# Transformer block: causal attention, layer norms and softmax-gated low-rank feed-forward

A Trainium2 kernel in raw Bass, and a series of changes to it. Each change is traced through the code, then its result is given.

`program_order` builds one event list, and each engine block walks that list and issues its own share of every event. TensorE fills three PSUM banks for ScalarE, three for VectorE, one for the attention values and one for transposes; `s_act_full`, `s_act_free`, `s_dve_full` and `s_dve_free` count the filling and draining of the first six. For each group of four heads SP copies split high and low parts of the queries and keys into one of `STACKS` pairs `stq` and `stk`. VectorE takes each row's maximum, and a `rows` DMA places it in `stq` beside two rows of -1 in `stk`, so that the score matmul subtracts it. Several names (`o_sb`, `xt`, `xh`, `y`, `avx`, `avt`) are views of other SBUF tensors, and semaphore counts, most of them computed from the list, order reuse across engines.

## The inputs

The reference program's inputs, by name, type and shape:

~~~text
L0_attn_X: float32 [2, 1024, 256]
L0_attn_ln_g: float32 [256]
L0_attn_ln_b: float32 [256]
L0_attn_Wq: float32 [256, 256]
L0_attn_bq: float32 [256]
L0_attn_Wk: float32 [256, 256]
L0_attn_bk: float32 [256]
L0_attn_Wv: float32 [256, 256]
L0_attn_bv: float32 [256]
L0_attn_Wo: float32 [256, 256]
L0_attn_bo: float32 [256]
L0_ffn_U: float32 [8, 256, 64]
L0_ffn_V: float32 [8, 64, 256]
L0_ffn_W1: float32 [256, 256]
L0_ffn_b1: float32 [256]
L0_ffn_W2: float32 [256, 8]
L0_ffn_b2: float32 [8]
~~~

## The kernel

This version passes the check below.

~~~python
from contextlib import ExitStack
import concourse.bass as bass
from concourse import mybir
ALU = mybir.AluOpType
ACT = mybir.ActivationFunctionType
AX = mybir.AxisListType
F32 = mybir.dt.float32
F32R = mybir.dt.float32r
BF16 = mybir.dt.bfloat16
I32 = mybir.dt.int32
P = 128
HEADS = 16
DH = 16
HPG = 4
VW = 32
CHUNK = 512
TPC = CHUNK // P
LN_EPS = 1e-5
MASKED = -1e30
RSQRT_MAGIC = float(0x5F3759DF)
RING = 3
STACKS = 3
PROBS = 3
PARTS = 3
HALF = PARTS * DH
def max_units(tiles):
    units = []
    for t in range(tiles):
        for k0 in range(0, (t + 1) * P, CHUNK):
            w = min(CHUNK, (t + 1) * P - k0)
            n = 4 if w == P else 2 if w == 2 * P else 1
            units += [(t, k0, w, tuple(range(j, j + n)), k0 + w == (t + 1) * P) for j in range(0, HPG, n)]
    return units
def score_steps(tiles):
    return [(c, kt, max(kt * P, c * CHUNK), kt == TPC * (c + 1) - 1)
            for c in range(tiles // TPC) for kt in range(TPC * (c + 1))]
def attention_order(b, groups, tiles, beside):
    units, steps = max_units(tiles), score_steps(tiles)
    U, ST = len(units), len(steps)
    per_chunk = [sum(u[0] // TPC == c for u in units) for c in range(tiles // TPC)]
    starts = [s for s in range(ST) if s == 0 or steps[s][0] != steps[s - 1][0]]
    order, issued, due = [], 0, []
    def issue_max(upto):
        nonlocal issued
        while issued < min(upto, groups * U):
            g, u = divmod(issued, U)
            order.append(("max", b, g, u))
            issued += 1
            c = units[u][0] // TPC
            if u == U - 1 or units[u + 1][0] // TPC != c:
                order.append(("split", b, g, c))
                due.append((issued + 3, g, c))
            while due and issued >= due[0][0]:
                order.append(("rows", b, *due.pop(0)[1:]))
    def target(k):
        first, second = per_chunk[0] + 6, U + 8
        if k < starts[1]:
            return first + (second - first) * k / starts[1]
        return second + (groups * U - second) * (k - starts[1]) / ((groups - 1) * ST - starts[1])
    issue_max(per_chunk[0] + 6)
    for k in range(groups * ST + 1):
        g, s = divmod(k, ST)
        for j in range(HPG):
            if k < groups * ST:
                if j == 0 and s in starts:
                    c = steps[s][0]
                    issue_max(g * U + sum(per_chunk[:c + 1]))
                    while due and (due[0][1], due[0][2]) <= (g, c):
                        order.append(("rows", b, *due.pop(0)[1:]))
                order.append(("score", b, g, s, j))
            issue_max(int(target(k + (j + 1) / HPG)))
            if k >= 2 and steps[(k - 2) % ST][3]:
                pg, pc = (k - 2) // ST, steps[(k - 2) % ST][0]
                if j == 1:
                    order.append(("drain", b, pg, pc))
                if j == 3:
                    order.append(("turn", b, pg, pc))
        if k:
            order.append(("value", b, *divmod(k - 1, ST)))
        order += beside.get(k, [])
    return order + [("drain", b, groups - 1, steps[-1][0]), ("turn", b, groups - 1, steps[-1][0])]
def program_order(batches, groups, tiles, parts):
    C = tiles // TPC
    ks, pairs = range(parts), range(0, tiles, 2)
    def chunk_tiles(c):
        return range(c * TPC, (c + 1) * TPC)
    def begin(b):
        o = []
        for c in range(C):
            o += [("xt", b, c, k) for k in ks]
            o += [("qk", b, m, c, w) for m in ks for w in range(2)]
            o.append(("stack", b, 0, c))
        return o + [("v", b, t) for t in pairs] + [("stack", b, g, c) for g in (1, 2) for c in range(C)]
    order = [("load", 0)] + [("ln1", 0, c) for c in range(C)]
    ST = len(score_steps(tiles))
    for b in range(batches):
        order += begin(b)
        last = (groups - 1) * ST
        beside = {
            last + 6: [("ot", b, 0, k) for k in ks] + [("r1", b, t) for t in pairs if t in chunk_tiles(0)] + [("ln2", b, 0)],
            last + 9: [("x1t", b, 0, k) for k in ks],
            last + 10: [("h", b, 0, k) for k in ks],
            last + 11: [("lg", b, 0)],
            last + 12: [("weigh", b, 0)],
        }
        for g in range(STACKS, groups):
            beside[(g - STACKS + 1) * ST] = [("stack", b, g, c) for c in range(C)]
        order += attention_order(b, groups, tiles, beside)
        order += [("ot", b, 1, k) for k in ks] + [("alpha", b, 0)]
        order += [("r1", b, t) for t in pairs if t in chunk_tiles(1)] + [("ln2", b, 1)]
        order += [("vx", b, 0), ("vx", b, 1), ("avt", b, 0), ("avt", b, 1)]
        order += [("x1t", b, 1, k) for k in ks] + [("h", b, 1, k) for k in ks] + [("lg", b, 1), ("weigh", b, 1)]
        if b + 1 < batches:
            order.append(("load", b + 1))
        order += [("vx", b, 2), ("u", b, 0), ("avt", b, 2), ("vx", b, 3), ("u", b, 1), ("alpha", b, 1)]
        for t in range(4, tiles + 2):
            order += [("vx", b, t)] * (t < tiles) + [("avt", b, t - 1)] * (t <= tiles) + [("u", b, t - 2)]
            if t == 6:
                order.append(("ln3", b, 0))
                order += [("ln1", b + 1, 0)] * (b + 1 < batches)
            if t == tiles - 1:
                order += [("ln1", b + 1, 1)] * (b + 1 < batches)
        order.append(("ln3", b, 1))
    return order
def block_kernel(nc, x, vecs, rows, wq, wk, wv, wo, w1, w2, vt, ut, out):
    NB, S, D = x.shape
    T = S // P
    C = S // CHUNK
    KC = D // P
    E = w2.shape[1]
    ER = vt.shape[1]
    RC = ER // P
    G = HEADS // HPG
    PAIRS = HPG // 2
    units, steps = max_units(T), score_steps(T)
    U, ST = len(units), len(steps)
    order = program_order(NB, G, T, KC)
    x_v = x.rearrange("b (t p) d -> b p t d", p=P)
    out_v = out.rearrange("b (t p) d -> b p t d", p=P)
    with ExitStack() as ctx:
        def sb(name, shape, dt=F32):
            return ctx.enter_context(nc.sbuf_tensor(name, shape, dt))
        def sem(name):
            return ctx.enter_context(nc.semaphore(name))
        w_qk = sb("w_qk", [P, KC, 2, D])
        w_v = sb("w_v", [P, KC, D])
        w_o = sb("w_o", [P, KC, D])
        w_1 = sb("w_1", [P, KC, D])
        w_2 = sb("w_2", [P, KC, E])
        v_t = sb("v_t", [P, KC, ER])
        u_t = sb("u_t", [P, RC, D])
        cols = sb("cols", [P, 5, KC])
        flat = sb("flat", [P, 2 * D + E])
        ident = sb("ident", [P, P])
        ident_b = sb("ident_b", [P, P], BF16)
        mask = sb("mask", [P, P], BF16)
        x_in = sb("x_in", [P, T, D])
        x1 = sb("x1", [P, T, D])
        qk = sb("qk", [P, 2, PARTS, C, KC, CHUNK])
        va = sb("va", [P, T, HEADS, VW])
        stq = [sb(f"stq{i}", [P, C, HPG, CHUNK], F32R) for i in range(STACKS)]
        stk = [sb(f"stk{i}", [P, C, PAIRS, CHUNK], F32R) for i in range(STACKS)]
        pr = [sb(f"pr{i}", [P, HPG, CHUNK]) for i in range(PROBS)]
        mx = sb("mx", [P, 2, 2, HPG, TPC])
        mhl = sb("mhl", [P, 2, 2, HPG, TPC], F32R)
        mrow = sb("mrow", [2 * HPG * TPC, 2, P], F32R)
        av_raw = sb("av_raw", [P, 2, CHUNK])
        rs = sb("rs", [P, TPC, HPG])
        st6 = sb("st6", [P, T, 6])
        mv = sb("mv", [P, T, 2])
        nv = sb("nv", [P, 4, TPC])
        rstd = sb("rstd", [P, T])
        lg = sb("lg", [P, C, TPC, E])
        le = sb("le", [P, C, TPC, E])
        sm = sb("sm", [P, C, TPC])
        alpha = sb("alpha", [P, C, TPC, E])
        qk_flat = qk[:].rearrange("p w r c m s -> p (w r c m s)")
        o_t, x1_t, h_t = (qk_flat[:, i * KC * S:(i + 1) * KC * S].rearrange("p (k s) -> p k s", k=KC) for i in range(3))
        xh, y = (pr[i][:].rearrange("p h (t d) -> p (h t) d", d=D) for i in range(2))
        o_sb = x1
        xt = pr[2][:].rearrange("p (c k) s -> p c k s", c=C)
        avx, avt = pr[2][:, 0:2, :], pr[2][:, 2:4, :]
        ps = ctx.enter_context(nc.psum_tensor("ps", [P, 8, CHUNK], F32))
        values_bank, turn_bank = ps[:, 6, :], ps[:, 7, :]
        s_cols = sem("s_cols")
        s_flat = sem("s_flat")
        s_w = {n: sem(f"s_w_{n}") for n in ("qk", "v", "o", "1", "2", "vt", "ut")}
        s_x = [sem(f"s_x{i}") for i in range(T // 2)]
        s_ident = sem("s_ident")
        s_mask = sem("s_mask")
        s_stack_init = sem("s_stack_init")
        s_ones = sem("s_ones")
        s_bo = sem("s_bo")
        s_dve = sem("s_dve")
        s_xh = sem("s_xh")
        s_act_full = sem("s_act_full")
        s_act_free = sem("s_act_free")
        s_dve_full = sem("s_dve_full")
        s_dve_free = sem("s_dve_free")
        s_high = sem("s_high")
        s_copied = sem("s_copied")
        s_stack = [[sem(f"s_stack{i}_{c}") for c in range(C)] for i in range(STACKS)]
        s_split = sem("s_split")
        s_turned = sem("s_turned")
        s_turn_free = sem("s_turn_free")
        s_rows = [sem(f"s_rows{i}") for i in range(2)]
        s_causal = sem("s_causal")
        s_value = sem("s_value")
        s_drain = sem("s_drain")
        s_x1 = sem("s_x1_done")
        s_logits = sem("s_logits")
        s_weighed = sem("s_weighed")
        s_y = sem("s_y")
        s_out = sem("s_out")
        def count(*kinds):
            return {ev: n + 1 for n, ev in enumerate(e for e in order if e[0] in kinds)}
        n_act = count("xt", "score", "ot", "x1t", "h", "avt")
        n_dve = count("qk", "v", "max", "r1", "lg", "vx", "u")
        n_high = count("qk")
        n_ln1, n_ln2, n_weigh = count("ln1"), count("ln2"), count("weigh")
        n_logits = count("lg")
        n_split, n_rows = count("split"), count("rows")
        n_turn = count("rows", "turn")
        n_value, n_drain = count("value"), count("drain")
        on_diagonal = [s for s, (c, kt, q0, _) in enumerate(steps) if q0 == kt * P]
        n_causal = {ev: n + 1 for n, ev in enumerate(e for e in order if e[0] == "value" and e[3] in on_diagonal)}
        LOADS = 16 * 3
        def act_bank(ev):
            return ps[:, RING + (n_act[ev] - 1) % RING, :]
        def dve_bank(ev):
            return ps[:, (n_dve[ev] - 1) % RING, :]
        def probs(b, g, s):
            return pr[(n_value["value", b, g, s] - 1) % PROBS]
        def stack_of(b, g):
            return (b * G + g) % STACKS
        def last_step(c):
            return [s for s in range(ST) if steps[s][0] == c][-1]
        def span(c):
            return slice(c * CHUNK, (c + 1) * CHUNK)
        def tile(t):
            return slice(t * P, (t + 1) * P)
        block = ctx.enter_context(nc.Block())
        @block.sync
        def _(sp):
            def weight(dst, src, name):
                sp.dma_start(dst, src.rearrange("(k p) n -> p k n", p=P)).then_inc(s_w[name], 16)
            for ev in order:
                kind, b = ev[:2]
                if kind == "load":
                    for i in range(T // 2):
                        if b and i == 0:
                            sp.wait_ge(s_x1, n_ln2["ln2", b - 1, C - 1])
                        sp.dma_start(x_in[:, 2 * i:2 * i + 2, :], x_v[b, :, 2 * i:2 * i + 2, :]).then_inc(s_x[i], 16)
                        if b == 0 and i == 1:
                            sp.dma_start(cols[:], vecs.rearrange("p (v k) -> p v k", v=5)).then_inc(s_cols, 16)
                            weight(w_qk[:, :, 0, :], wq, "qk")
                            weight(w_qk[:, :, 1, :], wk, "qk")
                    if b == 0:
                        sp.dma_start(flat[:], rows.partition_broadcast(P)).then_inc(s_flat, 16)
                        weight(w_v[:], wv, "v")
                if kind == "stack":
                    _, _, g, c = ev
                    sp.wait_ge(s_dve_free, n_dve["qk", b, KC - 1, c, 1])
                    sp.wait_ge(s_copied, n_high["qk", b, KC - 1, c, 1])
                    n = b * G + g
                    if n < STACKS:
                        sp.wait_ge(s_stack_init, 2 * (n + 1))
                    else:
                        sp.wait_ge(s_value, n_value["value", *divmod(n - STACKS, G), ST - 1])
                    loaded = s_stack[stack_of(b, g)][c]
                    sp.dma_start(stk[stack_of(b, g)][0:2 * HALF, c].bitcast(F32),
                                 qk[g * 2 * DH:(g + 1) * 2 * DH, 1, :, c]).then_inc(loaded, 16)
                    for i in range(2):
                        at = (2 * g + i) * DH
                        sp.dma_start(stq[stack_of(b, g)][i * HALF:(i + 1) * HALF, c, 2 * i:2 * i + 2].bitcast(F32),
                                     qk[at:at + DH, 0, :, c]).then_inc(loaded, 16)
                    if n == 0 and c == C - 1:
                        weight(w_o[:], wo, "o")
                        weight(w_1[:], w1, "1")
                        weight(w_2[:], w2, "2")
                        weight(v_t[:], vt, "vt")
                        weight(u_t[:], ut, "ut")
                if kind == "rows":
                    _, _, g, c = ev
                    sp.wait_ge(s_turn_free, n_turn[ev])
                    sp.dma_start(stq[stack_of(b, g)][2 * HALF:2 * HALF + 2, c].bitcast(F32),
                                 mrow[:, c, :].bitcast(F32)).then_inc(s_rows[c], 16)
                if kind == "ln3":
                    c = ev[2]
                    for i in range(c * TPC // 2, (c + 1) * TPC // 2):
                        sp.wait_ge(s_y, b * T + 2 * i + 2)
                        sp.dma_start(out_v[b, :, 2 * i:2 * i + 2, :], y[:, 2 * i:2 * i + 2, :]).then_inc(s_out, 16)
            sp.wait_ge(s_out, NB * 16 * (T // 2))
        @block.gpsimd
        def _(pool):
            pool.memset(ident[:], 0.0).then_inc(s_ident, 1)
            pool.wait_ge(s_ident, 1)
            pool.affine_select(out=ident[:], in_=ident[:], compare_op=ALU.not_equal, fill=1.0, base=0,
                               pattern=[[-1, P]], channel_multiplier=1).then_inc(s_ident, 1)
            pool.memset(ident_b[:], 0.0).then_inc(s_mask, 1)
            pool.memset(mask[:], 0.0).then_inc(s_mask, 1)
            pool.wait_ge(s_mask, 2)
            pool.affine_select(out=ident_b[:], in_=ident_b[:], compare_op=ALU.not_equal, fill=1.0, base=0,
                               pattern=[[-1, P]], channel_multiplier=1).then_inc(s_mask, 1)
            pool.affine_select(out=mask[:], in_=mask[:], compare_op=ALU.is_ge, fill=MASKED, base=0,
                               pattern=[[-1, P]], channel_multiplier=1).then_inc(s_mask, 1)
            pool.memset(va[:, :, :, DH:], 1.0).then_inc(s_ones, 1)
            for ev in order:
                kind, b = ev[:2]
                if kind == "ln1":
                    c = ev[2]
                    pool.wait_ge(s_flat, 16)
                    pool.wait_ge(s_xh, n_ln1[ev])
                    for t in range(c * TPC, (c + 1) * TPC):
                        pool.tensor_tensor(x_in[:, t, :], x_in[:, t, :], flat[:, D:2 * D], ALU.add).then_inc(s_bo, 1)
                if kind == "qk":
                    _, _, m, c, w = ev
                    pool.wait_ge(s_high, n_high[ev])
                    pool.tensor_copy(qk[:, w, 1 + w, c, m], qk[:, w, 0, c, m]).then_inc(s_copied, 1)
                if kind == "value" and ev in n_causal:
                    _, _, g, s = ev
                    q0 = steps[s][2]
                    blk = probs(b, g, s)[:, :, q0 % CHUNK:q0 % CHUNK + P]
                    pool.wait_ge(s_act_free, n_act["score", b, g, s, HPG - 1])
                    pool.affine_select(out=blk, in_=blk, compare_op=ALU.is_ge, fill=0.0, base=0,
                                       pattern=[[0, HPG], [1, P]], channel_multiplier=-1).then_inc(s_causal, 1)
        @block.scalar
        def _(act):
            act.wait_ge(s_cols, 16)
            for ev in order:
                kind, b = ev[:2]
                if kind in ("xt", "ot", "x1t", "h"):
                    _, _, c, k = ev
                    act.wait_ge(s_act_full, n_act[ev])
                    if kind == "xt":
                        ins = nc.scalar.activation(xt[:, c, k, :], act_bank(ev), ACT.Identity,
                                                   scale=cols[:, 0, k:k + 1], bias=cols[:, 1, k:k + 1])
                    elif kind == "h":
                        ins = nc.scalar.activation(h_t[:, k, span(c)], act_bank(ev), ACT.Relu, bias=cols[:, 4, k:k + 1])
                    else:
                        ins = nc.scalar.activation((o_t if kind == "ot" else x1_t)[:, k, span(c)], act_bank(ev), ACT.Copy)
                    ins.then_inc(s_act_free, 1)
                if kind == "qk":
                    _, _, m, c, w = ev
                    act.wait_ge(s_dve_full, n_dve[ev])
                    nc.scalar.activation(qk[:, w, 0, c, m].bitcast(F32R), dve_bank(ev),
                                         ACT.Identity, bias=cols[:, 2 + w, m:m + 1]).then_inc(s_high, 1)
                if kind == "score":
                    _, _, g, s, j = ev
                    c, kt, q0, _ = steps[s]
                    n = n_value["value", b, g, s]
                    if j == 0 and n > PROBS:
                        act.wait_ge(s_value, n - PROBS)
                    if j == 0 and b and g == 0 and s == 0:
                        act.wait_ge(s_out, b * 16 * (T // 2))
                    act.wait_ge(s_act_full, n_act[ev])
                    nc.scalar.activation(probs(b, g, s)[:, j, q0 - c * CHUNK:], act_bank(ev)[:, q0 - c * CHUNK:],
                                         ACT.Exp, scale=DH ** -0.5).then_inc(s_act_free, 1)
                if kind == "drain":
                    _, _, g, c = ev
                    act.wait_ge(s_value, n_value["value", b, g, last_step(c)])
                    n = n_drain[ev]
                    if n > 2:
                        before = [e for e in order if e[0] == "drain"][n - 3]
                        act.wait_ge(s_turned, n_turn["turn", *before[1:]])
                    nc.scalar.activation(av_raw[:, n % 2, :], values_bank, ACT.Copy).then_inc(s_drain, 1)
                if kind == "weigh":
                    c = ev[2]
                    act.wait_ge(s_logits, n_logits["lg", b, c])
                    nc.scalar.activation(le[:, c], lg[:, c], ACT.Exp).then_inc(s_weighed, 1)
                if kind == "avt":
                    t = ev[2]
                    act.wait_ge(s_act_full, n_act[ev])
                    if t >= 2:
                        act.wait_ge(s_dve_full, n_dve["u", b, t - 2])
                    nc.scalar.activation(avt[:, t % 2, :], act_bank(ev), ACT.Copy).then_inc(s_act_free, 1)
        @block.vector
        def _(dve):
            done = [0]
            def link(ins):
                done[0] += 1
                ins.then_inc(s_dve, 1)
                dve.wait_ge(s_dve, done[0])
            def make_rstd(c):
                v, i, yy, t = (nv[:, n, :] for n in range(4))
                link(nc.vector.tensor_scalar(v, mv[:, c * TPC:(c + 1) * TPC, 1], LN_EPS, None, ALU.add))
                link(nc.vector.tensor_scalar(i.bitcast(I32), v.bitcast(I32), 1, None, ALU.logical_shift_right))
                link(nc.vector.tensor_scalar(yy.bitcast(I32), i.bitcast(I32), -1.0, RSQRT_MAGIC, ALU.mult, ALU.add))
                for step in range(3):
                    link(nc.vector.tensor_tensor(t, yy, yy, ALU.mult))
                    link(nc.vector.scalar_tensor_tensor(i, t, -0.5, v, ALU.mult, ALU.mult))
                    dst = rstd[:, c * TPC:(c + 1) * TPC] if step == 2 else yy
                    link(nc.vector.scalar_tensor_tensor(dst, i, 1.5, yy, ALU.add, ALU.mult))
            def layer_norm(c, dst, src, sem_, each=False):
                ts = range(c * TPC, (c + 1) * TPC)
                for t in ts:
                    ins = nc.vector.bn_stats(st6[:, t, :], src[:, t, :])
                link(ins)
                for t in ts:
                    ins = nc.vector.bn_aggr(mv[:, t, :], st6[:, t, :])
                link(ins)
                make_rstd(c)
                for t in ts:
                    ins = nc.vector.tensor_scalar(dst[:, t, :], src[:, t, :], mv[:, t, 0:1], rstd[:, t:t + 1],
                                                  ALU.subtract, ALU.mult)
                    if each or t == ts[-1]:
                        ins.then_inc(sem_, 1)
            for i in range(STACKS):
                nc.vector.memset(stk[i][2 * HALF:2 * HALF + 2].bitcast(F32), -1.0).then_inc(s_stack_init, 1)
                nc.vector.memset(stq[i][0:2 * HALF].bitcast(F32), 0.0).then_inc(s_stack_init, 1)
            for ev in order:
                kind, b = ev[:2]
                if kind == "ln1":
                    c = ev[2]
                    for i in range(c * TPC // 2, (c + 1) * TPC // 2):
                        dve.wait_ge(s_x[i], 16 * (b + 1))
                    layer_norm(c, xh, x_in, s_xh)
                if kind == "qk":
                    _, _, m, c, w = ev
                    if n_high[ev] == 1:
                        dve.wait_ge(s_cols, 16)
                        dve.wait_ge(s_flat, 16)
                    dve.wait_ge(s_high, n_high[ev])
                    nc.vector.scalar_tensor_tensor(
                        qk[:, w, 2 - w, c, m].bitcast(F32R), dve_bank(ev), cols[:, 2 + w, m:m + 1],
                        qk[:, w, 0, c, m], ALU.add, ALU.subtract).then_inc(s_dve_free, 1)
                if kind == "v":
                    t = ev[2]
                    dve.wait_ge(s_dve_full, n_dve[ev])
                    nc.vector.tensor_tensor(
                        va[:, t:t + 2, :, 0:DH],
                        dve_bank(ev).rearrange("p (t h d) -> p t h d", t=2, h=HEADS),
                        flat[:, 0:D].rearrange("p (h d) -> p h d", h=HEADS).unsqueeze(1).to_broadcast([P, 2, HEADS, DH]),
                        ALU.add).then_inc(s_dve_free, 1)
                if kind == "max":
                    _, _, g, u = ev
                    t, k0, w, heads, _ = units[u]
                    dve.wait_ge(s_dve_full, n_dve[ev])
                    dst = mx[:, t // TPC, k0 // CHUNK, heads[0]:heads[-1] + 1, t % TPC]
                    src = dve_bank(ev)[:, 0:len(heads) * w].rearrange("p (h k) -> p h k", k=w)
                    nc.vector.tensor_reduce(dst, src, AX.X, ALU.max).then_inc(s_dve_free, 1)
                    last_max = n_dve[ev]
                if kind == "split":
                    _, _, g, c = ev
                    dve.wait_ge(s_dve_free, last_max)
                    whole = mx[:, c, 0]
                    if c:
                        link(nc.vector.tensor_tensor(whole, mx[:, c, 0], mx[:, c, 1], ALU.max))
                    if n_split[ev] > 2:
                        dve.wait_ge(s_turned, n_turn["rows", *divmod(b * G + g - 1, G), c])
                    link(nc.vector.tensor_copy(mhl[:, c, 0], whole))
                    nc.vector.tensor_tensor(mhl[:, c, 1], whole, mhl[:, c, 0].bitcast(F32),
                                            ALU.subtract).then_inc(s_split, 1)
                if kind == "rows":
                    _, _, g, c = ev
                    dve.wait_ge(s_turned, n_turn[ev])
                    if b * G + g:
                        dve.wait_ge(s_rows[c], 16 * (b * G + g))
                    nc.vector.tensor_copy(mrow[:, c, :], turn_bank[0:2 * HPG * TPC, 0:P]).then_inc(s_turn_free, 1)
                if kind == "turn":
                    _, _, g, c = ev
                    dve.wait_ge(s_turned, n_turn[ev])
                    o4 = turn_bank.rearrange("p (t h v) -> p t h v", t=TPC, h=HPG)
                    link(nc.vector.reciprocal(rs[:], o4[:, :, :, DH]))
                    nc.vector.tensor_tensor(
                        o_sb[:, c * TPC:(c + 1) * TPC, g * HPG * DH:(g + 1) * HPG * DH].rearrange(
                            "p t (h d) -> p t h d", h=HPG),
                        o4[:, :, :, 0:DH], rs[:].unsqueeze(3).to_broadcast([P, TPC, HPG, DH]),
                        ALU.mult).then_inc(s_turn_free, 1)
                if kind == "r1":
                    t = ev[2]
                    dve.wait_ge(s_dve_full, n_dve[ev])
                    dve.wait_ge(s_bo, b * T + t + 2)
                    nc.vector.tensor_tensor(x_in[:, t:t + 2, :], dve_bank(ev).rearrange("p (t d) -> p t d", t=2),
                                            x_in[:, t:t + 2, :], ALU.add).then_inc(s_dve_free, 1)
                    dve.wait_ge(s_dve_free, n_dve[ev])
                if kind == "ln2":
                    layer_norm(ev[2], x1, x_in, s_x1)
                if kind == "lg":
                    c = ev[2]
                    dve.wait_ge(s_dve_full, n_dve[ev])
                    b2 = flat[:, 2 * D:].unsqueeze(1).to_broadcast([P, TPC, E])
                    nc.vector.tensor_tensor(lg[:, c], dve_bank(ev)[:, 0:TPC * E].rearrange("p (t e) -> p t e", t=TPC), b2,
                                            ALU.add).then_inc(s_dve_free, 1)
                    dve.wait_ge(s_dve_free, n_dve[ev])
                    link(nc.vector.tensor_reduce(sm[:, c], lg[:, c], AX.X, ALU.max))
                    nc.vector.tensor_tensor(lg[:, c], lg[:, c], sm[:, c].unsqueeze(2).to_broadcast([P, TPC, E]),
                                            ALU.subtract).then_inc(s_logits, 1)
                if kind == "alpha":
                    c = ev[2]
                    dve.wait_ge(s_weighed, n_weigh["weigh", b, c])
                    link(nc.vector.tensor_reduce(sm[:, c], le[:, c], AX.X, ALU.add))
                    link(nc.vector.reciprocal(sm[:, c], sm[:, c]))
                    link(nc.vector.tensor_tensor(alpha[:, c], le[:, c], sm[:, c].unsqueeze(2).to_broadcast([P, TPC, E]),
                                                 ALU.mult))
                if kind == "vx":
                    t = ev[2]
                    dve.wait_ge(s_dve_full, n_dve[ev])
                    if t >= 2:
                        dve.wait_ge(s_act_full, n_act["avt", b, t - 2])
                    nc.vector.tensor_tensor(
                        avx[:, t % 2, :].rearrange("p (e r) -> p e r", e=E),
                        dve_bank(ev).rearrange("p (e r) -> p e r", e=E),
                        alpha[:, t // TPC, t % TPC, :].unsqueeze(2).to_broadcast([P, E, ER // E]),
                        ALU.mult).then_inc(s_dve_free, 1)
                if kind == "u":
                    t = ev[2]
                    dve.wait_ge(s_dve_full, n_dve[ev])
                    nc.vector.tensor_tensor(x1[:, t, :], dve_bank(ev)[:, 0:D], x1[:, t, :], ALU.add).then_inc(s_dve_free, 1)
                    last_sum = n_dve[ev]
                if kind == "ln3":
                    dve.wait_ge(s_dve_free, last_sum)
                    layer_norm(ev[2], y, x1, s_y, each=True)
        @block.tensor
        def _(pe):
            def take_act(ev):
                if n_act[ev] > RING:
                    pe.wait_ge(s_act_free, n_act[ev] - RING)
                return act_bank(ev)
            def take_dve(ev):
                if n_dve[ev] > RING:
                    pe.wait_ge(s_dve_free, n_dve[ev] - RING)
                return dve_bank(ev)
            def take_turn(ev):
                if n_turn[ev] > 1:
                    pe.wait_ge(s_turn_free, n_turn[ev] - 1)
            def weights(name, b, n=16):
                if b == 0:
                    pe.wait_ge(s_w[name], n)
            def turn(bank, src, c, k):
                for i in range(TPC):
                    last = nc.tensor.transpose(bank[:, tile(i)], src[:, c * TPC + i, tile(k)], ident[:])
                return last
            def product(out_, lhs, rhs, n):
                for k in range(n):
                    last = nc.tensor.matmul(out_, lhs(k), rhs(k), start=(k == 0), stop=(k == n - 1))
                return last
            pe.wait_ge(s_ident, 2)
            for ev in order:
                kind, b = ev[:2]
                if kind in ("xt", "ot", "x1t"):
                    _, _, c, k = ev
                    bank = take_act(ev)
                    if kind == "xt":
                        pe.wait_ge(s_xh, n_ln1["ln1", b, c])
                        src = xh
                    if kind == "ot":
                        pe.wait_ge(s_turn_free, n_turn["turn", b, G - 1, c])
                        src = o_sb
                    if kind == "x1t":
                        pe.wait_ge(s_x1, n_ln2["ln2", b, c])
                        src = x1
                    turn(bank, src, c, k).then_inc(s_act_full, 1)
                if kind == "qk":
                    _, _, m, c, w = ev
                    bank = take_dve(ev)
                    weights("qk", b, 32)
                    pe.wait_ge(s_act_free, n_act["xt", b, c, KC - 1])
                    product(bank, lambda k: w_qk[:, k, w, tile(m)], lambda k: xt[:, c, k, :], KC).then_inc(s_dve_full, 1)
                if kind == "v":
                    t = ev[2]
                    bank = take_dve(ev)
                    weights("v", b)
                    for i in range(2):
                        c, n = divmod(t + i, TPC)
                        last = product(bank[:, i * D:(i + 1) * D], lambda k: xt[:, c, k, tile(n)], lambda k: w_v[:, k, :], KC)
                    last.then_inc(s_dve_full, 1)
                if kind == "max":
                    _, _, g, u = ev
                    t, k0, w, heads, diagonal = units[u]
                    q, k = stq[stack_of(b, g)], stk[stack_of(b, g)]
                    if t % TPC == 0 and k0 == 0 and heads[0] == 0:
                        pe.wait_ge(s_stack[stack_of(b, g)][t // TPC], LOADS * ((b * G + g) // STACKS + 1))
                        if b == 0 and g == 0:
                            pe.wait_ge(s_mask, 4)
                    bank = take_dve(ev)
                    for i, j in enumerate(heads):
                        last = nc.tensor.matmul(bank[:, i * w:(i + 1) * w], q[0:2 * HALF, t // TPC, j, tile(t % TPC)],
                                                k[0:2 * HALF, k0 // CHUNK, j % 2, 0:w], start=True, stop=not diagonal)
                        if diagonal:
                            last = nc.tensor.matmul(bank[:, (i + 1) * w - P:(i + 1) * w], ident_b[:], mask[:],
                                                    start=False, stop=True)
                    last.then_inc(s_dve_full, 1)
                if kind == "rows":
                    _, _, g, c = ev
                    pe.wait_ge(s_split, n_split["split", b, g, c])
                    take_turn(ev)
                    nc.tensor.transpose(turn_bank[0:2 * HPG * TPC, 0:P],
                                        mhl[:, c].rearrange("p a h t -> p (a h t)").bitcast(F32),
                                        ident[:]).then_inc(s_turned, 1)
                if kind == "score":
                    _, _, g, s, j = ev
                    c, kt, q0, _ = steps[s]
                    if kt == 0 and j == 0:
                        pe.wait_ge(s_rows[c], 16 * (b * G + g + 1))
                    bank = take_act(ev)
                    nc.tensor.matmul(bank[:, q0 - c * CHUNK:], stk[stack_of(b, g)][0:2 * HALF + 2, kt // TPC, j % 2, tile(kt % TPC)],
                                     stq[stack_of(b, g)][0:2 * HALF + 2, c, j, q0 - c * CHUNK:],
                                     start=True, stop=True).then_inc(s_act_full, 1)
                if kind == "value":
                    _, _, g, s = ev
                    c, kt, q0, ends = steps[s]
                    if ev in n_causal:
                        pe.wait_ge(s_causal, n_causal[ev])
                    else:
                        pe.wait_ge(s_act_free, n_act["score", b, g, s, HPG - 1])
                    if n_value[ev] == 1:
                        pe.wait_ge(s_ones, 1)
                    if kt == 0:
                        pe.wait_ge(s_dve_free, n_dve["v", b, T - 2])
                        if n_drain["drain", b, g, c] > 1:
                            pe.wait_ge(s_drain, n_drain["drain", b, g, c] - 1)
                    for j in range(HPG):
                        last = nc.tensor.matmul(values_bank[j * VW:(j + 1) * VW, q0 - c * CHUNK:],
                                                va[:, kt, g * HPG + j, :], probs(b, g, s)[:, j, q0 - c * CHUNK:],
                                                start=(kt == 0), stop=ends)
                    last.then_inc(s_value, 1)
                if kind == "turn":
                    _, _, g, c = ev
                    n = n_drain["drain", b, g, c]
                    pe.wait_ge(s_drain, n)
                    take_turn(ev)
                    for i in range(TPC):
                        last = nc.tensor.transpose(turn_bank[:, tile(i)], av_raw[:, n % 2, tile(i)], ident[:])
                    last.then_inc(s_turned, 1)
                if kind == "r1":
                    t = ev[2]
                    bank = take_dve(ev)
                    weights("o", b)
                    pe.wait_ge(s_act_free, n_act["ot", b, t // TPC, KC - 1])
                    for i in range(2):
                        last = product(bank[:, i * D:(i + 1) * D], lambda k: o_t[:, k, tile(t + i)], lambda k: w_o[:, k, :], KC)
                    last.then_inc(s_dve_full, 1)
                if kind == "h":
                    _, _, c, m = ev
                    bank = take_act(ev)
                    weights("1", b)
                    pe.wait_ge(s_act_free, n_act["x1t", b, c, KC - 1])
                    product(bank, lambda k: w_1[:, k, tile(m)], lambda k: x1_t[:, k, span(c)], KC).then_inc(s_act_full, 1)
                if kind == "lg":
                    c = ev[2]
                    bank = take_dve(ev)
                    weights("2", b)
                    pe.wait_ge(s_act_free, n_act["h", b, c, KC - 1])
                    for i in range(TPC):
                        last = product(bank[:, i * E:(i + 1) * E], lambda k: h_t[:, k, tile(c * TPC + i)],
                                       lambda k: w_2[:, k, :], KC)
                    last.then_inc(s_dve_full, 1)
                if kind == "vx":
                    t = ev[2]
                    bank = take_dve(ev)
                    weights("vt", b)
                    product(bank, lambda k: x1_t[:, k, tile(t)], lambda k: v_t[:, k, :], KC).then_inc(s_dve_full, 1)
                if kind == "avt":
                    t = ev[2]
                    bank = take_act(ev)
                    pe.wait_ge(s_dve_free, n_dve["vx", b, t])
                    for r in range(RC):
                        last = nc.tensor.transpose(bank[:, tile(r)], avx[:, t % 2, tile(r)], ident[:])
                    last.then_inc(s_act_full, 1)
                if kind == "u":
                    t = ev[2]
                    bank = take_dve(ev)
                    weights("ut", b)
                    pe.wait_ge(s_act_free, n_act["avt", b, t])
                    product(bank[:, 0:D], lambda k: avt[:, t % 2, tile(k)], lambda k: u_t[:, k, :], RC).then_inc(s_dve_full, 1)
def kernel(**inputs):
    import numpy as np
    import concourse.bacc as bacc
    from concourse.bass_utils import run_bass_kernel_spmd
    a = {k: np.asarray(v) for k, v in inputs.items()}
    x = a["L0_attn_X"]
    D = x.shape[-1]
    n = D // P
    def by_pairs(v):
        return v.reshape(-1, HEADS // HPG, 2, n, DH).transpose(0, 3, 1, 2, 4).reshape(v.shape)
    def by_partition(v):
        return v.reshape(n, P).T
    vecs = np.concatenate([by_partition(v) for v in (
        a["L0_attn_ln_g"], a["L0_attn_ln_b"], by_pairs(a["L0_attn_bq"]), by_pairs(a["L0_attn_bk"]), a["L0_ffn_b1"])], axis=1)
    rows = np.concatenate([a["L0_attn_bv"], a["L0_attn_bo"], a["L0_ffn_b2"]])
    ins = {
        "x": x, "vecs": vecs, "rows": rows,
        "wq": by_pairs(a["L0_attn_Wq"]), "wk": by_pairs(a["L0_attn_Wk"]), "wv": a["L0_attn_Wv"], "wo": a["L0_attn_Wo"],
        "w1": a["L0_ffn_W1"], "w2": a["L0_ffn_W2"],
        "vt": a["L0_ffn_V"].transpose(2, 0, 1).reshape(D, -1),
        "ut": a["L0_ffn_U"].transpose(0, 2, 1).reshape(-1, D),
    }
    nc = bacc.Bacc("TRN2", target_bir_lowering=False, num_devices=1)
    arrays, args = {}, []
    for name, v in ins.items():
        v = np.ascontiguousarray(v)
        arrays[f"in_{name}"] = v
        args.append(nc.dram_tensor(f"in_{name}", v.shape, mybir.dt.from_np(v.dtype), kind="ExternalInput").ap())
    out = nc.dram_tensor("out_y", x.shape, mybir.dt.from_np(x.dtype), kind="ExternalOutput").ap()
    block_kernel(nc, *args, out)
    r = run_bass_kernel_spmd(nc, [arrays], core_ids=[0])
    return r.results[0]["out_y"]
~~~

## The check

Each version is built for the chip and then run in the instruction-level simulator with its race detector on. The run must end, and the outputs must be finite and agree with the reference within bounds. A version can fail by a data race (a PSUM bank conflict among them), a semaphore race, a deadlock, NaN or inf, wrong values, a read of memory that it has not written, or a refusal by the build. The simulator fills memory that was never written with NaN and refuses most reads of bytes that still belong to an earlier tile.

## Change 1, to the kernel above

~~~diff
--- before.py
+++ after.py
@@ -189,6 +189,7 @@
         s_ident = sem("s_ident")
         s_mask = sem("s_mask")
         s_stack_init = sem("s_stack_init")
+        s_minus = sem("s_minus")
         s_ones = sem("s_ones")
         s_bo = sem("s_bo")
         s_dve = sem("s_dve")
@@ -264,7 +265,7 @@
                     sp.wait_ge(s_copied, n_high["qk", b, KC - 1, c, 1])
                     n = b * G + g
                     if n < STACKS:
-                        sp.wait_ge(s_stack_init, 2 * (n + 1))
+                        sp.wait_ge(s_stack_init, n + 1)
                     else:
                         sp.wait_ge(s_value, n_value["value", *divmod(n - STACKS, G), ST - 1])
                     loaded = s_stack[stack_of(b, g)][c]
@@ -294,6 +295,7 @@
         @block.gpsimd
         def _(pool):
             pool.memset(ident[:], 0.0).then_inc(s_ident, 1)
+            pool.memset(stq[0][0:2 * HALF].bitcast(F32), 0.0).then_inc(s_stack_init, 1)
             pool.wait_ge(s_ident, 1)
             pool.affine_select(out=ident[:], in_=ident[:], compare_op=ALU.not_equal, fill=1.0, base=0,
                                pattern=[[-1, P]], channel_multiplier=1).then_inc(s_ident, 1)
@@ -305,6 +307,8 @@
             pool.affine_select(out=mask[:], in_=mask[:], compare_op=ALU.is_ge, fill=MASKED, base=0,
                                pattern=[[-1, P]], channel_multiplier=1).then_inc(s_mask, 1)
             pool.memset(va[:, :, :, DH:], 1.0).then_inc(s_ones, 1)
+            for i in range(1, STACKS):
+                pool.memset(stq[i][0:2 * HALF].bitcast(F32), 0.0).then_inc(s_stack_init, 1)
             for ev in order:
                 kind, b = ev[:2]
                 if kind == "ln1":
@@ -406,8 +410,7 @@
                     if each or t == ts[-1]:
                         ins.then_inc(sem_, 1)
             for i in range(STACKS):
-                nc.vector.memset(stk[i][2 * HALF:2 * HALF + 2].bitcast(F32), -1.0).then_inc(s_stack_init, 1)
-                nc.vector.memset(stq[i][0:2 * HALF].bitcast(F32), 0.0).then_inc(s_stack_init, 1)
+                nc.vector.memset(stk[i][2 * HALF:2 * HALF + 2].bitcast(F32), -1.0).then_inc(s_minus, 1)
             for ev in order:
                 kind, b = ev[:2]
                 if kind == "ln1":
@@ -592,6 +595,8 @@
                     _, _, g, s, j = ev
                     c, kt, q0, _ = steps[s]
                     if kt == 0 and j == 0:
+                        if b == g == c == 0:
+                            pe.wait_ge(s_minus, STACKS)
                         pe.wait_ge(s_rows[c], 16 * (b * G + g + 1))
                     bank = take_act(ev)
                     nc.tensor.matmul(bank[:, q0 - c * CHUNK:], stk[stack_of(b, g)][0:2 * HALF + 2, kt // TPC, j % 2, tile(kt % TPC)],
~~~

The change moves the zeroing of `stq` from VectorE to GpSimd, signals the -1 rows of `stk` on a new semaphore `s_minus`, and adjusts the waits. Two things are to be checked: whether `s_stack_init` at `n + 1` means that `stq[n]` is zeroed before its DMA loads, and whether the one wait on `s_minus` precedes every read of those `stk` rows.

GpSimd increments `s_stack_init` three times: at `pool.memset(stq[0][0:2 * HALF].bitcast(F32), 0.0)` near its head, then for `stq[1]` and `stq[2]` in `for i in range(1, STACKS)`. Each of its cores takes instructions in FIFO order, and an instruction completes when all cores have finished it, so the counts arrive in buffer order. SP asks for 1, 2 and 3 with `n` = 0, 1 and 2; later groups wait on `s_value`. The waits ahead of these memsets are on `s_ident` and `s_mask`, which GpSimd fills itself. A count of `n + 1` therefore means rows 0:96 of `stq[n]` are zero before its loads, and all three values are reached.

VectorE's three memsets of rows 96:98 of `stk` each add 1 to `s_minus`, and TensorE asks for `STACKS`, 3. The condition `b == g == c == 0` with `kt` and `j` at 0 selects the first score of the list. `max` reads only `0:2 * HALF`; scores alone read the -1 rows, and TensorE starts matmuls in program order. The single wait precedes every such read.

Verdict: it passes the check.

Result: the version passed the check.

## Change 2, on top of change 1

~~~diff
--- before.py
+++ after.py
@@ -595,8 +595,6 @@
                     _, _, g, s, j = ev
                     c, kt, q0, _ = steps[s]
                     if kt == 0 and j == 0:
-                        if b == g == c == 0:
-                            pe.wait_ge(s_minus, STACKS)
                         pe.wait_ge(s_rows[c], 16 * (b * G + g + 1))
                     bank = take_act(ev)
                     nc.tensor.matmul(bank[:, q0 - c * CHUNK:], stk[stack_of(b, g)][0:2 * HALF + 2, kt // TPC, j % 2, tile(kt % TPC)],
~~~

The change removes TensorE's wait on `s_minus` before the first score, leaving the wait on `s_rows`. Two things are to be checked: whether `s_rows` can reach its count only after VectorE has issued the -1 memsets of every `stk[i]`, and whether those memsets have landed by the time the later `mrow` copy signals `s_turn_free`.

The first score waits for 16 on `s_rows[0]`, which SP's `rows` DMA supplies. SP issues that DMA behind `sp.wait_ge(s_turn_free, n_turn[ev])`, a wait for 1. The first increment of `s_turn_free` belongs to VectorE's `tensor_copy` into `mrow`. In VectorE's program the three memsets of `stk[i][2 * HALF:2 * HALF + 2]` stand before `for ev in order`, and its queue is strict FIFO. `s_rows` can reach 16 only after all three have been issued.

Those memsets write from partition 96, quadrant 3. The next Vector instruction is the `bn_stats` of `ln1`, writing `st6` from partition 0. The Trainium skill, "VectorE: DVE Perf Modes", gives an instruction whose output starts in another quadrant than the previous output into the same memory as held until every earlier Vector instruction has finished. `link(ins)` then waits for the last `bn_stats` before VectorE goes on, long before the `mrow` copy. The -1 rows have landed when `s_turn_free` is signalled. `max` reads only `0:2 * HALF`, later scores follow the first on TensorE, and `s_minus` merely ends at 3 unread.

Verdict: it passes the check.

Result: the version passed the check.

## Change 3, to the kernel above

~~~diff
--- before.py
+++ after.py
@@ -19,7 +19,7 @@
 MASKED = -1e30
 RSQRT_MAGIC = float(0x5F3759DF)
 RING = 3
-STACKS = 3
+STACKS = 2
 PROBS = 3
 PARTS = 3
 HALF = PARTS * DH
~~~

The change lowers `STACKS` from 3 to 2, so two pairs of `stq` and `stk` buffers serve the four head groups. Two things are to be checked: whether each `s_value` wait in SP's `stack` branch can be met without SP instructions queued behind it, and whether the loads that `program_order` issues into each slot match the `LOADS` counts awaited on `s_stack`.

`begin` still queues `stack` events for `g in (1, 2)`. With two slots, `n` = 2 no longer satisfies `n < STACKS`, so SP waits for `s_value` at `n_value["value", 0, 0, ST - 1]`. `ST` is 4 + 8 = 12, so the wait is for 12. The `rows` events of group 0 come later in the list and therefore behind this wait on SP. TensorE's first score waits for 16 on `s_rows[0]`, which that `rows` DMA supplies, and every `value` stands behind the score. `s_value` stays 0 and SP stays blocked. TensorE has issued 17 `max` units after 8 `qk` and 4 `v`, so VectorE stops waiting for `s_dve_full` to reach 30. ScalarE lacks scores, and GpSimd lacks the exponentials. The wait cannot be met.

`range(STACKS, groups)` now starts at 2, so group 2 is queued a second time. Slot 0 would receive 48 and then twice 48 per chunk, while group 2 awaits `LOADS * 2` = 96, and the repeat would rewrite the slot under its readers. SP stops at the first copy, so the deadlock is met first.

Verdict: it deadlocks.

Result: the version deadlocked.

~~~text
DeadlockException: Deadlock detected!
simulate(): machine quiescent with 41 timeline(s) still parked — deadlock:
  core 0 I-1653: parked on SemWait { wait: SyncWait { sync_type: semaphore, id: 122, ant_name: Some("s_dve_full"), wait_mode: sem_ge_imm, wait_value: Some(30), wait_reg: None }, receive_overhead_ns: 7 }
  core 0 I-1655: parked on DeviceAcquire { device: Engine { engine: DVE, component: WAIT_STAGE }, role: OTHER, parts: DeviceParts { mask: 65535, mode: 0 } }
  core 0 I-1657: parked on DeviceAcquire { device: Engine { engine: DVE, component: WAIT_STAGE }, role: OTHER, parts: DeviceParts { mask: 65535, mode: 0 } }
  core 0 I-1659: parked on DeviceAcquire { device: Engine { engine: DVE, component: WAIT_STAGE }, role: OTHER, parts: DeviceParts { mask: 65535, mode: 0 } }
[cut]
~~~

## Change 4, on top of change 1

~~~diff
--- before.py
+++ after.py
@@ -265,7 +265,7 @@
                     sp.wait_ge(s_copied, n_high["qk", b, KC - 1, c, 1])
                     n = b * G + g
                     if n < STACKS:
-                        sp.wait_ge(s_stack_init, n + 1)
+                        sp.wait_ge(s_stack_init, 2 * (n + 1))
                     else:
                         sp.wait_ge(s_value, n_value["value", *divmod(n - STACKS, G), ST - 1])
                     loaded = s_stack[stack_of(b, g)][c]
~~~

The change makes SP wait for `s_stack_init` to reach `2 * (n + 1)` instead of `n + 1` before the first loads into each stack buffer. Two things are to be checked: whether `stq[n]` is zeroed before the DMA writes into it once that wait is met, and whether the increments of `s_stack_init` add up to the largest value awaited.

In the version it starts from, `s_stack_init` is incremented by GpSimd's memsets of `stq[0]`, `stq[1]` and `stq[2]`, completing in that order; VectorE's memsets of `stk` count on `s_minus`. For `n` = 0 the wait asks for 2, which is reached when `stq[0]` and `stq[1]` are zero. The first loads are therefore ordered behind their zeroing, one memset more strictly than needed.

The three increments bring the semaphore to 3 and no further. For `n` = 1 SP asks for 4, at the `stack` event of group 1, chunk 0, in `begin`. SP executes its list in order, so the `rows` DMA of group 0 behind that wait is never issued and `s_rows[0]` stays 0. TensorE passes `pe.wait_ge(s_minus, STACKS)` and stops at the first score's wait for 16 on `s_rows[0]`. It has filled 8 `qk`, 4 `v` and 17 `max` banks, so VectorE stops waiting for `s_dve_full` at 30. ScalarE waits for that score, and GpSimd for the four exponentials that take `s_act_free` to 8. Every engine is parked behind SP's unreachable count.

Verdict: it deadlocks.

Result: the version deadlocked.

~~~text
DeadlockException: Deadlock detected!
simulate(): machine quiescent with 41 timeline(s) still parked — deadlock:
  core 0 I-1631: parked on SemWait { wait: SyncWait { sync_type: semaphore, id: 123, ant_name: Some("s_dve_full"), wait_mode: sem_ge_imm, wait_value: Some(30), wait_reg: None }, receive_overhead_ns: 7 }
  core 0 I-1633: parked on DeviceAcquire { device: Engine { engine: DVE, component: WAIT_STAGE }, role: OTHER, parts: DeviceParts { mask: 65535, mode: 0 } }
  core 0 I-1635: parked on DeviceAcquire { device: Engine { engine: DVE, component: WAIT_STAGE }, role: OTHER, parts: DeviceParts { mask: 65535, mode: 0 } }
  core 0 I-1637: parked on DeviceAcquire { device: Engine { engine: DVE, component: WAIT_STAGE }, role: OTHER, parts: DeviceParts { mask: 65535, mode: 0 } }
[cut]
~~~
